# A change to a kernel

A Trainium2 kernel in raw Bass. Each change is traced through the code before it is run; then its result is given, and at the end why.

## The inputs

From the reference program:

~~~python
kernel_name = 'mk_seq_postln_d1_jaxref_r8_e687d2'
_drawn_inputs = setup_inputs
def setup_inputs(seed: int=0):
    np.random.seed(seed)
    _w = jnp.asarray
    def _L0_attn_setup():
        import jax, jax.numpy as jnp
        import numpy as np
        DIM = 128
        HEADS = 16
        HEAD_DIM = DIM // HEADS
        FEAT = 32
        B, N = (4, 512)
        def _elu1(x):
            return jnp.where(x > 0, x + 1.0, jnp.exp(x))
        key = jax.random.key(seed)
        k_x, k_qkv, k_proj, k_wo, k_bo = jax.random.split(key, 5)
        x = jax.random.normal(k_x, (B, N, DIM), dtype=jnp.float32)
        w_qkv = jax.random.normal(k_qkv, (DIM, 3 * DIM), dtype=jnp.float32) * (1.0 / np.sqrt(DIM))
        proj_matrix = jax.random.normal(k_proj, (HEADS, HEAD_DIM, FEAT), dtype=jnp.float32) * (1.0 / np.sqrt(HEAD_DIM))
        w_out = jax.random.normal(k_wo, (DIM, DIM), dtype=jnp.float32) * (1.0 / np.sqrt(DIM))
        b_out = jax.random.normal(k_bo, (DIM,), dtype=jnp.float32) * 0.01
        return {'x': x, 'w_qkv': w_qkv, 'proj_matrix': proj_matrix, 'w_out': w_out, 'b_out': b_out}
    _L0_attn_in = _L0_attn_setup()
    def _L0_ffn_setup():
        import jax, jax.numpy as jnp
        import numpy as np
        B, S, H, F, E = (4, 256, 128, 512, 8)
        key = jax.random.key(seed)
        ks = jax.random.split(key, 8)
        s = 1.0 / np.sqrt(H)
        sf = 1.0 / np.sqrt(F)
        return {'x': jax.random.normal(ks[0], (B, S, H), jnp.float32), 'wr': jax.random.uniform(ks[1], (H, E), jnp.float32, -s, s), 'br': jax.random.uniform(ks[2], (E,), jnp.float32, -s, s), 'w1': jax.random.uniform(ks[3], (E, H, F), jnp.float32, -s, s), 'b1': jax.random.uniform(ks[4], (E, F), jnp.float32, -s, s), 'w2': jax.random.uniform(ks[5], (E, F, H), jnp.float32, -sf, sf), 'b2': jax.random.uniform(ks[6], (E, H), jnp.float32, -sf, sf)}
    _L0_ffn_in = _L0_ffn_setup()
    _d = {'L0_attn_x': _L0_attn_in['x'], 'L0_attn_w_qkv': _L0_attn_in['w_qkv'], 'L0_attn_proj_matrix': _L0_attn_in['proj_matrix'], 'L0_attn_w_out': _L0_attn_in['w_out'], 'L0_attn_b_out': _L0_attn_in['b_out'], 'L0_ffn_wr': _L0_ffn_in['wr'], 'L0_ffn_br': _L0_ffn_in['br'], 'L0_ffn_w1': _L0_ffn_in['w1'], 'L0_ffn_b1': _L0_ffn_in['b1'], 'L0_ffn_w2': _L0_ffn_in['w2'], 'L0_ffn_b2': _L0_ffn_in['b2']}
    _x0 = _d['L0_attn_x']
    _d['L0_attn_x'] = jax.random.normal(jax.random.fold_in(jax.random.key(seed), 1), (4, 1024, 128), dtype=_x0.dtype)
    del _x0
    return _d
def setup_inputs(seed=0):
    import zlib
    import numpy as np
    out = dict(_drawn_inputs(seed))
    spreads = {}
    factors = {'L0_ffn_b1': 3.144}
    for name, (base, spread) in spreads.items():
        noise = np.random.default_rng([zlib.crc32(name.encode()), seed]).standard_normal(out[name].shape)
        drawn = base * np.exp(spread * noise) if base else spread * noise
        out[name] = jnp.asarray(drawn.astype(out[name].dtype))
    for name, factor in factors.items():
        out[name] = (out[name] * factor).astype(out[name].dtype)
    return out
~~~

## The kernel

This version passes the check below. Parts that the changes do not touch are left out, as marked.

~~~python
from contextlib import ExitStack
import concourse.bass as bass
from concourse import mybir
F32 = mybir.dt.float32
F32R = mybir.dt.float32r
BF16 = mybir.dt.bfloat16
I32 = mybir.dt.int32
U32 = mybir.dt.uint32
ALU = mybir.AluOpType
ACT = mybir.ActivationFunctionType
AX = mybir.AxisListType
ENG = mybir.EngineType
P = 128
LN_EPS = 1e-5
DEN_EPS = 1e-8
def build(nc, x, w_qkv, proj, w_out, b_out, wr, br, w1, b1, w2, b2, out):
    B, N, D = x.shape
    H, HD, F = proj.shape
    E, _, FF = w1.shape
    T = B * N // P
    TB = N // P
    GT = 4
    G = T // GT
    NF = H * F
    C = NF // P
    HC = H // C
    CD = HC * HD
    FC = FF // P
    NT = T + E - 1
    CAP = B * N + P
# ... lines 31 to 34 left out
    out_rows = out.rearrange("b n d -> (b n) d")
    x_groups = x_rows.rearrange("(g i p) d -> g p i d", i=GT, p=P)
    sorted_rows = nc.dram_tensor("sorted_rows", [E * CAP, RW], F32, kind="Internal").ap()
    ctx = ExitStack()
    with ctx:
        def sb(name, shape, dt=F32):
            return ctx.enter_context(nc.sbuf_tensor(name, shape, dt))
        def sem(name):
            return ctx.enter_context(nc.semaphore(name))
        pair = [ctx.enter_context(nc.psum_tensor(f"pair{i}", [P, 1024], F32)) for i in range(3)]
        bank = [pair[i // 2][:, (i % 2) * 512:(i % 2 + 1) * 512] for i in range(6)]
        bank += [ctx.enter_context(nc.psum_tensor(f"bank{i}", [P, 512], F32)) for i in range(6, 8)]
        ident = sb("ident", [P, P])
        before = sb("before", [P, P], BF16)
# ... lines 49 to 55 left out
        wkv_part = sb("wkv_part", [P, 2, NF + D], F32R)
        block_mask = sb("block_mask", [P, 2 * D])
        ones_kv = sb("ones_kv", [P, CD])
        den_eps = sb("den_eps", [P, 1])
        zero = sb("zero", [P, 1])
        wout_sb = sb("wout_sb", [P, D])
# ... lines 62 to 71 stand in the diff
        VB = 4
        xr = sb("xr", [P, 2, GT, D])
        xT_all = sb("xT_all", [P, 2, T * P], F32R)
        kfeat = sb("kfeat", [P, 2, NF])
        vals = sb("vals", [P, VB, D])
        kvT = sb("kvT", [P, 2 * D])
        kv_diag = sb("kv_diag", [P, B * 2 * D])
        QB = 3
        XR = 4
        xg = sb("xg", [P, 2, GT, D])
        qexp = sb("qexp", [P, QB, 512])
        qfeat = sb("qfeat", [P, 2, C, 512])
# ... lines 84 to 113 left out
        tile_no = sb("tile_no", [1, NT])
        past = sb("past", [1, NT, E - 1])
        past_jump = sb("past_jump", [1, NT, E - 1])
        t_expert = sb("t_expert", [1, NT])
        t_jump = sb("t_jump", [1, NT])
        t_row = sb("t_row", [1, NT])
# ... lines 120 to 143 stand in the diff
        w_turned = sem("w_turned")
        w_turn_kept = sem("w_turn_kept")
        proj_ready = sem("proj_ready")
        w_feat_pre = sem("w_feat_pre")
        w_high = sem("w_high")
        w_low = sem("w_low")
        x_loaded = [sem("x_loaded0"), sem("x_loaded1")]
        x_turned = sem("x_turned")
# ... lines 152 to 170 left out
        attn_pre = sem("attn_pre")
# ... lines 172 to 193 left out
        row_ready = sem("row_ready")
        pick_ready = sem("pick_ready")
        next_ready = sem("next_ready")
        dest_ready = sem("dest_ready")
        scattered = [sem(f"scattered{i}") for i in range(XR)]
        tab_step = sem("tab_step")
# ... lines 200 to 214 stand in the diff
        ve3_ready = sem("ve3_ready")
# ... lines 216 to 222 stand in the diff
        def offset(eng, kind, table, t, most):
            if t == 0:
                eng.wait_ge(tab_step, TAB_A)
            if t == NA:
                eng.wait_ge(tab_step, TAB_A + TAB_B)
            return nc.values_load(table[0:1, t:t + 1], engines=(kind,), min_val=0, max_val=most,
                                  skip_runtime_bounds_check_because="made on the chip from counts that add up")
        def product(out, weights, moving, spans, stop=True):
            for w, m in ((0, 0), (0, 1), (1, 0)):
                for to, of in spans:
                    last = nc.tensor.matmul(out[:, to], weights[:, w, :], moving[:, m, of], start=(w + m == 0), stop=(w == 1))
            return last
        HALF = NF // 2
        kv_spans = [(slice(0, HALF), slice(0, HALF)), (slice(512, 512 + HALF + D), slice(HALF, NF + D))]
        keys = [pair[i][:, :].rearrange("p (a f) -> p a f", a=2)[:, :, 0:HALF] for i in range(3)]
        values = [pair[i][:, 512 + HALF:512 + HALF + D] for i in range(3)]
        kvT_part = [pair[i][:, HALF:512] for i in range(3)]
        kv_bank, xT_bank = bank[6], bank[7]
# ... lines 241 to 252 stand in the diff
        ORDER, t = [], -2
        for s in range(G + 4):
            ORDER.append(("group", s))
# ... lines 256 to 262 stand in the diff
        @block.sync
        def _(sp):
            sp.dma_start(wqkv_sb[:, :], w_qkv).then_inc(const_in, 16)
            sp.dma_start(proj_sb[:, :], proj.rearrange("h d f -> (h d) f")).then_inc(const_in, 16)
            sp.dma_start(xr[:, 0, :, :], x_groups[0]).then_inc(x_loaded[0], 16)
            sp.dma_start(xr[:, 1, :, :], x_groups[1]).then_inc(x_loaded[1], 16)
            sp.dma_start(wout_sb[:, :], w_out).then_inc(const_in, 16)
# ... lines 270 to 298 stand in the diff
                load_rows(t)
            sp.wait_ge(tab_step, TAB_A + 1)
            sp.wait_ge(pool_consts, 1)
            for e in range(E):
                at = sp.value_load(pad_at[0:1, e:e + 1], min_val=0, max_val=E * CAP - P)
                sp.dma_start(sorted_rows[bass.ds(at, P), :], pad_rows[:, :]).then_inc(padded, 16)
            sp.wait_ge(padded, 16 * E)
            for i in range(XR):
                sp.wait_ge(scattered[i], 16 * GT * G // XR)
# ... lines 308 to 310 left out
        def _(pool):
            g_ = nc.gpsimd
            g_.memset(ident[:, :], 1.0).then_inc(zeroed, 1)
            g_.memset(before[:, :], 1.0).then_inc(zeroed, 1)
            g_.memset(head_mask[:, :], 1.0).then_inc(zeroed, 1)
# ... lines 316 to 319 left out
            g_.memset(block_mask[:, :], 1.0).then_inc(zeroed, 1)
            g_.memset(onehot[:, :, :], 0.0)
            g_.memset(minus_half[:, :], -0.5)
            g_.memset(x1[:, :, :, :], 0.0).then_inc(zeroed, 1)
            g_.memset(pad_rows[:, :], 0.0).then_inc(zeroed, 1)
# ... lines 325 to 333 left out
            g_.affine_select(out=block_mask[:, :], in_=block_mask[:, :], compare_op=ALU.is_ge, fill=0.0, base=0,
                             pattern=[[0, 2 * C], [-F, HC], [0, HD]], channel_multiplier=1).then_inc(zeroed, 1)
            pool.wait_ge(zeroed, 8)
            g_.affine_select(out=head_mask[:, :], in_=head_mask[:, :], compare_op=ALU.is_ge, fill=0.0, base=HD - 1,
                             pattern=[[HD, H]], channel_multiplier=-1)
            g_.affine_select(out=block_mask[:, :], in_=block_mask[:, :], compare_op=ALU.is_ge, fill=0.0, base=F - 1,
                             pattern=[[0, 2 * C], [F, HC], [0, HD]], channel_multiplier=-1)
            g_.iota(expert_no[:, :], pattern=[[1, E]], base=0, channel_multiplier=0, allow_small_or_imprecise_dtypes=True)
            g_.iota(region[:, :], pattern=[[CAP, E]], base=0, channel_multiplier=0, allow_small_or_imprecise_dtypes=True)
# ... lines 343 to 355 stand in the diff
                    pool.wait_ge(const_in, 16 * 6)
                pool.wait_ge(xg_loaded[par], 16 * (g // 2 + 1))
                g_.tensor_tensor(xg[:, par, :, :], xg[:, par, :, :],
                                 bout_sb[:, :].unsqueeze(1).to_broadcast([P, GT, D]), ALU.add).then_inc(xb_done, 1)
            def inverse_deviation(g):
                par = g % 2
                pool.wait_ge(ve_ready, g + 1)
                reach(pool, x1_ready, g - 1)
                g_.tensor_tensor(rstd[:, par, :], var_eps[:, par, :], minus_half[:, :], ALU.pow).then_inc(rstd_ready, 1)
            def token_numbers(g):
                ring = g % XR
                if g >= XR:
                    pool.wait_ge(scattered[ring], 16 * GT * (g // XR))
                g_.iota(x1[:, ring, :, D:D + 1].bitcast(I32), pattern=[[P, GT], [0, 1]], base=g * GT * P,
                        channel_multiplier=1).then_inc(number_ready, 1)
            def scatter(g, tiles):
                ring = g % XR
# ... lines 373 to 375 left out
                for i in tiles:
                    g_.indirect_dma_start(out=sorted_rows, out_offset=bass.IndirectOffsetOnAxis(ap=dest[:, ring, i:i + 1], axis=0),
                                          in_=x1[:, ring, i, :], in_offset=None).then_inc(scattered[ring], 16)
            def group_step(s):
                if 0 <= s - 2 < G:
                    token_numbers(s - 2)
                    inverse_deviation(s - 2)
                if 0 <= s - 4 < G:
                    scatter(s - 4, range(GT))
# ... lines 385 to 402 stand in the diff
                else:
                    tile_step(s)
            for i in range(NY):
                pool.wait_ge(stored[i], 16 * len(range(i, NT, NY)))
        @block.tensor
        def _(pe):
            mm = nc.tensor.matmul
            pe.wait_ge(pool_consts, 1)
# ... lines 411 to 416 stand in the diff
                mm(bank[1 + i][:, :], wT[:, i, :], proj_diag[:, :, :].rearrange("p h f -> p (h f)"),
                   start=True, stop=True).then_inc(w_feat_pre, 1)
            pe.wait_ge(w_high, 3)
            pe.wait_ge(w_low, 3)
            def turn(t):
                b = t // TB
                pe.wait_ge(x_loaded[(t // GT) % 2], 16 * (b + 1))
                reach(pe, xT_low, t)
                nc.tensor.transpose(xT_bank[:, 0:P], xr[:, (t // GT) % 2, t % GT, :], ident[:, :]).then_inc(x_turned, 1)
            def keys_values(t):
# ... lines 427 to 430 left out
                product(pair[t % 3], xT_all[:, :, t * P:(t + 1) * P], wkv_part, kv_spans).then_inc(kv_pre, 1)
            def add_kv(t):
# ... lines 433 to 437 left out
                for a in range(2):
                    for k in range(C):
                        heads = slice(k * CD, (k + 1) * CD)
                        last = mm(kv_bank[heads, a * P:(a + 1) * P], ones_kv[:, :] if a else vals[:, t % VB, heads],
                                  kfeat[:, t % 2, k * P:(k + 1) * P],
                                  start=(t % TB == 0 and a == 0), stop=(t % TB == TB - 1), skip_group_check=True)
                last.then_inc(kv_added, 1)
            def turn_kv(b):
                pe.wait_ge(kvT_kept, b + 1)
                pe.wait_ge(k_done, min((b + 1) * TB + 2, T))
                for a in range(2):
                    last = nc.tensor.transpose(kvT_part[kvT_pair(b)][:, a * P:(a + 1) * P], kvT[:, a * P:(a + 1) * P], ident[:, :])
                last.then_inc(kvT_turned, 1)
# ... lines 451 to 459 left out
            def q_chunk(g, k):
                n = g * C + k
                reach(pe, q_done, n - QB + 1)
                product(q_bank[n % QB], wq_part[:, :, k * P:(k + 1) * P], xT_all[:, :, g * 512:(g + 1) * 512],
                        [(slice(0, 512), slice(0, 512))]).then_inc(q_pre, 1)
            def attend(g):
# ... lines 466 to 469 left out
                for a in range(2):
                    for k in range(C):
                        heads = slice(k * CD, (k + 1) * CD)
                        at = (b * 2 + a) * D + k * CD
                        last = mm((den_bank, num_bank)[a == 0][heads, :], kv_diag[:, at:at + CD], qfeat[:, g % 2, k, :],
                                  start=True, stop=True, skip_group_check=True)
                last.then_inc(attn_pre, 1)
            def project(g):
                pe.wait_ge(attnT_ready, g + 1)
                reach(pe, res_ready, g)
                for i in range(GT):
                    last = mm(o_bank[:, i * P:(i + 1) * P], attnT[:, g % 2, i * P:(i + 1) * P], wout_sb[:, :],
                              start=True, stop=True)
                last.then_inc(out_pre, 1)
            def turn_x1(g):
                pe.wait_ge(x1_ready, g + 1)
                reach(pe, x1T_ready, g)
                for i in range(GT):
                    last = nc.tensor.transpose(t2_bank[:, i * P:(i + 1) * P], x1[:, g % XR, i, 0:D], ident[:, :])
                last.then_inc(x1_turned, 1)
            def scores(g):
                pe.wait_ge(x1T_ready, g + 1)
                reach(pe, next_ready, g)
                for i in range(GT):
                    last = mm(s_bank[:, i * E:(i + 1) * E], x1T[:, g % 2, i * P:(i + 1) * P], wr_sb[:, :],
                              start=True, stop=True)
                last.then_inc(score_pre, 1)
            def ranks(g):
# ... lines 498 to 500 left out
                for i in range(GT):
                    last = mm(s_bank[:, 64 + (i + 1) * E:64 + (GT + 1) * E], ones_bf[:, :],
                              onehot[:, i:i + 1, :].to_broadcast([P, GT - i, E]), start=False, stop=(i == GT - 1))
                last.then_inc(rank_pre, 1)
            def group_step(s):
# ... lines 506 to 514 left out
                if 0 <= s - 2 < G:
                    project(s - 2)
                if 0 <= s - 1 < G:
                    attend(s - 1)
                if 0 <= s - 3 < G:
                    scores(s - 3)
                if s < G:
                    q_chunk(s, 3)
            w_at = {}
# ... lines 524 to 555 stand in the diff
                    turn(s + 2)
                if 0 <= s + 1 < NT:
                    up(s + 1)
# ... lines 559 to 567 stand in the diff
                else:
                    tile_step(s)
        @block.scalar
        def _(act):
            a_ = nc.scalar
            a_.preload_act_table_set("natural_log_exp_and_others")
            act.wait_ge(w_turned, 2)
            a_.copy(wT[:, :, :].rearrange("p a b -> p (a b)"), bank[0][:, 0:2 * P]).then_inc(w_turn_kept, 1)
            a_.copy(wkv_part[:, 0, NF:NF + D], wqkv_sb[:, 2 * D:3 * D]).then_inc(w_high, 1)
            for i in (1, 0):
                act.wait_ge(w_feat_pre, 2 - i)
                a_.copy((wq_part, wkv_part)[i][:, 0, 0:NF], bank[1 + i][:, :]).then_inc(w_high, 1)
            act.wait_ge(pool_consts, 1)
            def keep_xT(t):
                act.wait_ge(x_turned, t + 1)
                a_.copy(xT_all[:, 0, t * P:(t + 1) * P], xT_bank[:, 0:P]).then_inc(xT_high, 1)
            def exp_keys(t):
# ... lines 585 to 587 left out
                if t % 2:
                    a_.activation(e, keys[t % 3], ACT.Relu, bias=zero[:, :], scale=-1.0).then_inc(k_neg, 1)
                    act.wait_ge(k_neg, t // 2 + 1)
                    a_.activation(kexp[:, t % 3, :], kexp[:, t % 3, :], ACT.Exp, bias=zero[:, :], scale=-1.0).then_inc(k_exp, 1)
                else:
                    a_.activation(e, keys[t % 3], ACT.Exp).then_inc(k_exp, 1)
            def keep_values(t):
                reach(act, kv_added, t - VB + 1)
                a_.copy(vals[:, t % VB, :], values[t % 3]).then_inc(v_ready, 1)
            def keep_kvT(b):
                act.wait_ge(kv_added, (b + 1) * TB)
                reach(act, kvT_turned, b)
                a_.copy(kvT[:, :], kv_bank[:, 0:2 * P]).then_inc(kvT_kept, 1)
# ... lines 601 to 608 left out
            def exp_q(g, k):
# ... lines 610 to 612 left out
                if k in BY_RELU:
                    a_.activation(qexp[:, n % QB, :], q_bank[n % QB][:, :], ACT.Relu, bias=zero[:, :], scale=-1.0).then_inc(q_neg, 1)
                    act.wait_ge(q_neg, g * len(BY_RELU) + BY_RELU.index(k) + 1)
                    a_.activation(qexp[:, n % QB, :], qexp[:, n % QB, :], ACT.Exp, bias=zero[:, :], scale=-1.0).then_inc(q_exp, 1)
                else:
                    a_.activation(qexp[:, n % QB, :], q_bank[n % QB][:, :], ACT.Exp).then_inc(q_exp, 1)
            def inverse(g):
                act.wait_ge(attn_pre, g + 1)
                reach(act, rden_ready, g - 1)
                a_.activation(den_inv[:, g % 2, :], den_bank[:, :], ACT.Ln, bias=den_eps[:, :]).then_inc(log_ready, 1)
                act.wait_ge(log_ready, g + 1)
                a_.activation(den_inv[:, g % 2, :], den_inv[:, g % 2, :], ACT.Exp, bias=zero[:, :], scale=-1.0).then_inc(inv_ready, 1)
            def layer_norm(g):
                par = g % 2
                act.wait_ge(shift_ready, g + 1)
                act.wait_ge(number_ready, g + 1)
                for i in range(GT):
                    last = a_.activation(x1[:, g % XR, i, 0:D], res[:, par, i, :], ACT.Identity,
                                         bias=shift[:, par, i:i + 1], scale=rstd[:, par, i:i + 1])
                last.then_inc(x1_ready, 1)
            def keep_x1T(g):
                act.wait_ge(x1_turned, g + 1)
                reach(act, score_pre, g - 1)
                a_.copy(x1T[:, g % 2, :], t2_bank[:, :]).then_inc(x1T_ready, 1)
            def group_step(s):
# ... lines 638 to 640 left out
                if 0 <= s - 3 < G:
                    keep_x1T(s - 3)
                if s < G:
                    exp_q(s, 2)
                if 0 <= s - 1 < G:
                    inverse(s - 1)
                if s < G:
# ... lines 648 to 671 stand in the diff
                else:
                    tile_step(s)
        @block.vector
        def _(dve):
            v = nc.vector
            dve.wait_ge(pool_consts, 1)
# ... lines 678 to 683 stand in the diff
            for i in (1, 0):
                dve.wait_ge(w_high, 3 - i)
                part = (wq_part, wkv_part)[i]
                v.tensor_tensor(part[:, 1, 0:NF], bank[1 + i][:, :], part[:, 0, 0:NF].bitcast(F32), ALU.subtract).then_inc(w_low, 1)
            def low_part(t):
                dve.wait_ge(xT_high, t + 1)
                v.tensor_tensor(xT_all[:, 1, t * P:(t + 1) * P], xT_bank[:, 0:P], xT_all[:, 0, t * P:(t + 1) * P].bitcast(F32),
                                ALU.subtract).then_inc(xT_low, 1)
            def features(t):
# ... lines 693 to 702 left out
                if t % 2:
                    v.scalar_tensor_tensor(f, k, 0.0, e, ALU.max, ALU.add).then_inc(k_done, 1)
                else:
                    v.scalar_tensor_tensor(f, k, 1.0, e, ALU.add, ALU.max).then_inc(k_done, 1)
            def keep_kv(b):
                dve.wait_ge(kvT_turned, b + 1)
                v.tensor_tensor(kv_diag[:, b * 2 * D:(b + 1) * 2 * D], kvT_part[kvT_pair(b)], block_mask[:, :],
                                ALU.mult).then_inc(kv_kept, 1)
# ... lines 711 to 716 left out
            def q_features(g, k):
# ... lines 718 to 720 left out
                if k in BY_RELU:
                    v.scalar_tensor_tensor(qfeat[:, g % 2, k, :], q_bank[n % QB][:, :], 0.0, qexp[:, n % QB, :],
                                           ALU.max, ALU.add).then_inc(q_done, 1)
                else:
                    v.tensor_scalar(qexp[:, n % QB, :], qexp[:, n % QB, :], 1.0, None, ALU.min).then_inc(q_min, 1)
                    dve.wait_ge(q_min, g * (C - len(BY_RELU)) + k // 2 + 1)
                    v.scalar_tensor_tensor(qfeat[:, g % 2, k, :], q_bank[n % QB][:, :], 1.0, qexp[:, n % QB, :],
                                           ALU.add, ALU.max).then_inc(q_done, 1)
            def normalise_attn(g):
                dve.wait_ge(inv_ready, g + 1)
                v.scalar_tensor_tensor(newton[:, :], den_bank[:, :], DEN_EPS, den_inv[:, g % 2, :],
                                       ALU.add, ALU.mult).then_inc(newton_ready, 1)
                dve.wait_ge(newton_ready, g + 1)
                v.scalar_tensor_tensor(newton[:, :], newton[:, :], 2.0, den_inv[:, g % 2, :],
                                       ALU.subtract, ALU.mult).then_inc(rden_ready, 1)
                dve.wait_ge(rden_ready, g + 1)
                reach(dve, out_pre, g - 1)
                v.scalar_tensor_tensor(attnT[:, g % 2, :], num_bank[:, :], -1.0, newton[:, :],
                                       ALU.mult, ALU.mult).then_inc(attnT_ready, 1)
            def residual(g):
                par = g % 2
# ... lines 742 to 744 left out
                v.tensor_tensor(res[:, par, :, :], o_bank[:, :].rearrange("p (i d) -> p i d", i=GT), xg[:, par, :, :],
                                ALU.add).then_inc(res_ready, 1)
                dve.wait_ge(res_ready, g + 1)
                for i in range(GT):
                    last = v.bn_stats(stats[:, i, :], res[:, par, i, :])
                last.then_inc(stats_ready, 1)
                dve.wait_ge(stats_ready, g + 1)
                for i in range(GT):
                    last = v.bn_aggr(mean_var[:, par, i, :], stats[:, i, :])
                last.then_inc(mv_ready, 1)
                dve.wait_ge(mv_ready, g + 1)
                v.tensor_scalar(var_eps[:, par, :], mean_var[:, par, :, 1], LN_EPS, None, ALU.add).then_inc(ve_ready, 1)
            def shift_of(g):
                par = g % 2
                dve.wait_ge(rstd_ready, g + 1)
                reach(dve, x1_ready, g - 1)
                v.scalar_tensor_tensor(shift[:, par, :], mean_var[:, par, :, 0], -1.0, rstd[:, par, :],
                                       ALU.mult, ALU.mult).then_inc(shift_ready, 1)
            def route(g):
                dve.wait_ge(score_pre, g + 1)
                v.tensor_tensor(score[:, :, :], s_bank[:, 0:GT * E].rearrange("p (i e) -> p i e", e=E),
                                br_sb[:, :].unsqueeze(1).to_broadcast([P, GT, E]), ALU.add).then_inc(score_ready, 1)
                dve.wait_ge(score_ready, g + 1)
                for i in range(GT):
                    last = v.max(top[:, i, :], score[:, i, :])
                last.then_inc(top_ready, 1)
                dve.wait_ge(top_ready, g + 1)
                for i in range(GT):
                    last = v.max_index(top_at[:, i, :], top[:, i, :], score[:, i, :])
                last.then_inc(top_at_ready, 1)
                dve.wait_ge(top_at_ready, g + 1)
                v.tensor_tensor(onehot[:, 0:GT, :], expert_no[:, :].unsqueeze(1).to_broadcast([P, GT, E]),
                                top_at[:, :, 0:1].to_broadcast([P, GT, E]), ALU.is_equal).then_inc(onehot_ready, 1)
            def rows(g):
                ring = g % XR
# ... lines 780 to 783 left out
                v.tensor_tensor(row_of[:, :, :], slots[:, 0:GT, :], next_row[:, :].unsqueeze(1).to_broadcast([P, GT, E]),
                                ALU.add).then_inc(row_ready, 1)
                dve.wait_ge(row_ready, g + 1)
                v.tensor_tensor(next_row[:, :], slots[:, GT, :], next_row[:, :], ALU.add).then_inc(next_ready, 1)
                v.tensor_tensor(row_pick[:, :, :], row_of[:, :, :], onehot[:, 0:GT, :], ALU.mult).then_inc(pick_ready, 1)
                dve.wait_ge(pick_ready, g + 1)
                if g >= XR:
                    dve.wait_ge(scattered[ring], 16 * GT * (g // XR))
                with nc.allow_low_precision(reason="row numbers are exact integers"):
                    v.tensor_reduce(dest[:, ring, :], row_pick[:, :, :], AX.X, ALU.add).then_inc(dest_ready, 1)
# ... lines 794 to 811 left out
            def then(ins):
                done[0] += 1
                ins.then_inc(tab_step, 1)
                dve.wait_ge(tab_step, done[0])
# ... lines 816 to 820 left out
            def experts_of_tiles(lo, hi):
                tiles, n = slice(lo, hi), hi - lo
                then(v.tensor_tensor(past[:, tiles, :], tile_no[:, tiles].unsqueeze(2).to_broadcast([1, n, E - 1]),
                                     tiles_end[:, 1:E].unsqueeze(1).to_broadcast([1, n, E - 1]), ALU.is_ge))
                then(v.tensor_reduce(t_expert[:, tiles], past[:, tiles, :], AX.X, ALU.add))
                then(v.tensor_tensor(past_jump[:, tiles, :], past[:, tiles, :],
                                     jump[:, :].unsqueeze(1).to_broadcast([1, n, E - 1]), ALU.mult))
                then(v.tensor_reduce(t_jump[:, tiles], past_jump[:, tiles, :], AX.X, ALU.add))
                then(v.scalar_tensor_tensor(t_row[:, tiles], tile_no[:, tiles], float(P), t_jump[:, tiles], ALU.mult, ALU.add))
# ... lines 830 to 836 stand in the diff
                then(v.tensor_tensor_scan(tiles_end[:, 1:E + 1], ones_e[:, :], tiles_f[:, :], 0.0, ALU.mult, ALU.add))
                then(v.tensor_scalar(tiles_end[:, :], tiles_end[:, :], float(NA), None, ALU.min))
                then(v.tensor_tensor(first_tiles[:, :], tiles_end[:, 1:E + 1], tiles_end[:, 0:E], ALU.subtract))
                then(v.tensor_scalar(jump[:, :], first_tiles[:, 0:E - 1], -float(P), float(CAP), ALU.mult, ALU.add))
                experts_of_tiles(0, NA)
                then(v.tensor_copy(row_tab[:, 0:NA], t_row[:, 0:NA]))
                weights_of_tiles(0, NA)
                assert done[0] == TAB_A
            def last_tables_counts():
                dve.wait_ge(next_ready, G)
                then(v.tensor_copy(pad_at[:, :], next_row[0:1, :]))
                tiles_of_experts(P - 1)
                then(v.tensor_tensor(left[:, :], tiles_f[:, :], first_tiles[:, :], ALU.subtract))
                then(v.tensor_tensor_scan(tiles_end[:, 1:E + 1], ones_e[:, :], left[:, :], float(NA), ALU.mult, ALU.add))
                then(v.tensor_tensor(kept[:, :], tiles_f[:, 0:E - 1], first_tiles[:, 1:E], ALU.subtract))
            def last_tables_experts():
                then(v.tensor_scalar(jump[:, :], kept[:, :], -float(P), float(CAP), ALU.mult, ALU.add))
                then(v.tensor_scalar(base[:, :], first_tiles[:, 0:1], -float(NA), float(P), ALU.add, ALU.mult))
                experts_of_tiles(NA, NT)
            def last_tables_rows():
                then(v.tensor_scalar(row_tab[:, NA:NT], t_row[:, NA:NT], base[:, :], next_row[0:1, E - 1:E], ALU.add, ALU.min))
# ... lines 858 to 897 stand in the diff
                    if s == GA + 3:
                        first_tables()
                else:
                    tile_step(s)
                    if s in MORE_TABLES:
                        (last_tables_counts, last_tables_experts, last_tables_rows)[s - MORE_TABLES[0]]()
# ... lines 904 to 924 left out
~~~

## The check

Each version is built for the chip and then run in the instruction-level simulator with its race detector on. The run must end, and the outputs must be finite and agree with the reference within bounds. A version can fail by a data race, a semaphore race, a deadlock, NaN or inf, wrong values, a read of memory that it has not written, or a refusal by the build. The simulator fills memory that was never written with NaN and refuses most reads of bytes that still belong to an earlier tile.

## Change 1, to the kernel above

~~~diff
--- before.py
+++ after.py
@@ -62,10 +62,12 @@
         bout_sb = sb("bout_sb", [P, D])
         wr_sb = sb("wr_sb", [P, E])
         br_sb = sb("br_sb", [P, E])
-        w1_raw = sb("w1_raw", [P, 2, FF])
-        w1_part = sb("w1_part", [P, 2, E * FF], F32R)
+        WB = 6
+        w1_slot = sb("w1_slot", [P, WB, FF])
         w2_sb = sb("w2_sb", [P, E * FF])
-        b12_sb = sb("b12_sb", [P, E * (FF + D)])
+        b1_rows = sb("b1_rows", [E * FC, P])
+        b1_cols = sb("b1_cols", [P, E * FC])
+        b2_sb = sb("b2_sb", [P, E * D])
         minus_half = sb("minus_half", [P, GT])
         expert_no = sb("expert_no", [P, E])
         region = sb("region", [P, E])
@@ -120,24 +122,27 @@
         pad_at = sb("pad_at", [1, E], I32)
         row_tab = sb("row_tab", [1, NT], I32)
         w_tab = sb("w_tab", [1, NT], I32)
+        c_tab = sb("c_tab", [1, NT], I32)
         b_tab = sb("b_tab", [1, NT], I32)
         pad_rows = sb("pad_rows", [P, RW])
         XS = 12
         NY = 4
         xs = sb("xs", [P, XS, RW])
-        xsT = sb("xsT", [P, 2, 2, P], F32R)
-        res3 = sb("res3", [P, 2, D])
+        RB = 4
+        NP = (NT + 1) // 2
+        xsT = sb("xsT", [P, 2, P])
+        res3 = sb("res3", [P, RB, D])
         stats3 = sb("stats3", [P, 6])
-        mv3 = sb("mv3", [P, 2, 2])
-        ve3 = sb("ve3", [P, 2, 1])
-        rstd3 = sb("rstd3", [P, 2, 1])
-        shift3 = sb("shift3", [P, 2, 1])
+        mv3 = sb("mv3", [P, RB, 2])
+        ve3 = sb("ve3", [P, 2, 2])
+        rstd3 = sb("rstd3", [P, 2, 2])
         yx = sb("yx", [P, 2, D])
         y = sb("y", [P, NY, D])
         const_in = sem("const_in")
-        w1_loaded = [sem("w1_loaded0"), sem("w1_loaded1")]
-        w1_high = sem("w1_high")
-        w1_ready = sem("w1_ready")
+        w1_loaded = [sem(f"w1_loaded{i}") for i in range(WB)]
+        b1_in = sem("b1_in")
+        b1_turned = sem("b1_turned")
+        b1_ready = sem("b1_ready")
         ffn_in = sem("ffn_in")
         zeroed = sem("zeroed")
         pool_consts = sem("pool_consts")
@@ -200,15 +205,11 @@
         padded = sem("padded")
         xs_loaded = [sem(f"xs_loaded{i}") for i in range(XS)]
         xs_turned = sem("xs_turned")
-        xsT_high = sem("xsT_high")
-        xsT_low = sem("xsT_low")
+        xsT_ready = sem("xsT_ready")
         hid_pre = sem("hid_pre")
-        hid_ready = sem("hid_ready")
-        hid_turned = sem("hid_turned")
         hT_ready = sem("hT_ready")
         y_pre = sem("y_pre")
         yx_ready = sem("yx_ready")
-        shift3_ready = sem("shift3_ready")
         res3_ready = sem("res3_ready")
         stats3_ready = sem("stats3_ready")
         mv3_ready = sem("mv3_ready")
@@ -216,7 +217,7 @@
         rstd3_ready = sem("rstd3_ready")
         y_ready = sem("y_ready")
         stored = [sem(f"stored{i}") for i in range(NY)]
-        TAB_A, TAB_B = 16, 18
+        TAB_A, TAB_B = 17, 19
         def reach(eng, s, count):
             if not isinstance(count, int) or count > 0:
                 eng.wait_ge(s, count)
@@ -241,12 +242,12 @@
         def kvT_pair(b):
             return ((b + 1) * TB + 4) % 3 if b < B - 1 else 2
         kexp = qexp
-        hid, hT = qfeat[:, 0, 0:2, :], qfeat[:, 0, 2:4, :]
+        hT = qfeat[:, 0, 2:4, :]
         q_bank = [bank[0], bank[1], bank[2]]
         num_bank, den_bank = bank[3], bank[4]
         o_bank, t2_bank, s_bank = bank[5], bank[6], bank[7]
         BY_RELU = (0, 2)
-        xs_bank, h_bank, hT_bank, y_bank = bank[0], [bank[1], bank[2]], bank[3], bank[4]
+        xs_bank, h_bank, y_bank = bank[0], [bank[1], bank[2]], bank[4]
         GA = 5
         NA = -((E * (P - 1) - GA * GT * P) // P)
         TILE_STEPS_AFTER = {G + 1: 4, G + 2: 4}
@@ -256,7 +257,7 @@
             for _ in range(TILE_STEPS_AFTER.get(s, 0)):
                 ORDER.append(("tile", t))
                 t += 1
-        ORDER += [("tile", i) for i in range(t, NT + 2)]
+        ORDER += [("tile", i) for i in range(t, NT + 3)]
         MORE_TABLES = range(t, t + 3)
         assert 0 < NA < NT and t + 4 < NA
         block = ctx.enter_context(nc.Block())
@@ -270,29 +271,28 @@
             sp.dma_start(bout_sb[:, :], b_out.rearrange("(a d) -> a d", a=1).to_broadcast([P, D])).then_inc(const_in, 16)
             sp.dma_start(wr_sb[:, :], wr).then_inc(const_in, 16)
             sp.dma_start(br_sb[:, :], br.rearrange("(a d) -> a d", a=1).to_broadcast([P, E])).then_inc(const_in, 16)
-            w1_rows = w1.rearrange("e h f -> (e h) f")
-            for i in range(2, max(G, E + 2)):
-                if i < G:
-                    sp.wait_ge(x_turned, (i - 1) * GT)
-                    sp.dma_start(xr[:, i % 2, :, :], x_groups[i]).then_inc(x_loaded[i % 2], 16)
-                if i - 2 < E:
-                    e = i - 2
-                    reach(sp, w1_ready, e - 1)
-                    sp.dma_start(w1_raw[:, e % 2, :], w1_rows[e * P:(e + 1) * P, :]).then_inc(w1_loaded[e % 2], 16)
+            sp.dma_start(b1_rows[:, :], b1.rearrange("e (c p) -> (e c) p", p=P)).then_inc(b1_in, 16)
+            for i in range(2, G):
+                sp.wait_ge(x_turned, (i - 1) * GT)
+                sp.dma_start(xr[:, i % 2, :, :], x_groups[i]).then_inc(x_loaded[i % 2], 16)
             sp.dma_start(w2_sb[:, :].rearrange("p (e c h) -> p e c h", e=E, c=FC),
                          w2.rearrange("e (c p) h -> p e c h", p=P)).then_inc(ffn_in, 16)
-            b12 = b12_sb[:, :].rearrange("p (e f) -> p e f", e=E)
-            sp.dma_start(b12[:, :, 0:FF], b1.unsqueeze(0).to_broadcast([P, E, FF])).then_inc(ffn_in, 16)
-            sp.dma_start(b12[:, :, FF:FF + D], b2.unsqueeze(0).to_broadcast([P, E, D])).then_inc(ffn_in, 16)
+            sp.dma_start(b2_sb[:, :].rearrange("p (e f) -> p e f", e=E),
+                         b2.unsqueeze(0).to_broadcast([P, E, D])).then_inc(ffn_in, 16)
             for g in range(G):
                 reach(sp, res_ready, g - 1)
                 sp.dma_start(xg[:, g % 2, :, :], x_groups[g]).then_inc(xg_loaded[g % 2], 16)
+            w1_pieces = w1.rearrange("e h (c d) -> (e h c) d", d=P)
             def load_rows(t):
                 reach(sp, xs_turned, t - XS + 1)
                 if t >= XS:
                     sp.wait_ge(stored[t % NY], 16 * ((t - XS) // NY + 1))
                 at = offset(sp, ENG.SP, row_tab, t, E * CAP - P)
                 sp.dma_start(xs[:, t % XS, :], sorted_rows[bass.ds(at, P), :]).then_inc(xs_loaded[t % XS], 16)
+                reach(sp, hid_pre, FC * (t - WB + 1))
+                at = offset(sp, ENG.SP, w_tab, t, (E - 1) * FF)
+                sp.dma_start(w1_slot[:, t % WB, :], w1_pieces[bass.ds(at, FF), :].rearrange("(p c) d -> p (c d)", c=FC)
+                             ).then_inc(w1_loaded[t % WB], 16)
             for i in range(XR):
                 sp.wait_ge(scattered[i], 16 * GT * len(range(i, GA, XR)))
             for t in range(NA):
@@ -343,13 +343,6 @@
             g_.iota(next_row[:, :], pattern=[[CAP, E]], base=0, channel_multiplier=0, allow_small_or_imprecise_dtypes=True)
             g_.iota(tile_no[:, :], pattern=[[1, NT]], base=0, channel_multiplier=0, allow_small_or_imprecise_dtypes=True)
             g_.iota(pad_rows[:, D:D + 1].bitcast(I32), pattern=[[0, 1]], base=NO_TOKEN, channel_multiplier=0).then_inc(pool_consts, 1)
-            for e in range(E):
-                units = slice(e * FF, (e + 1) * FF)
-                pool.wait_ge(w1_loaded[e % 2], 16 * (e // 2 + 1))
-                g_.tensor_copy(w1_part[:, 0, units], w1_raw[:, e % 2, :]).then_inc(w1_high, 1)
-                pool.wait_ge(w1_high, e + 1)
-                g_.tensor_tensor(w1_part[:, 1, units], w1_raw[:, e % 2, :], w1_part[:, 0, units].bitcast(F32),
-                                 ALU.subtract).then_inc(w1_ready, 1)
             def residual_base(g):
                 par = g % 2
                 if g == 0:
@@ -385,18 +378,21 @@
                 if s < G:
                     residual_base(s)
             last_token = pool.to_reg(B * N - 1)
+            def inverse_deviations(j):
+                n = min(2, NT - 2 * j)
+                pool.wait_ge(ve3_ready, j + 1)
+                reach(pool, y_ready, 2 * (j - 1))
+                g_.tensor_tensor(rstd3[:, j % 2, 0:n], ve3[:, j % 2, 0:n], minus_half[:, 0:n], ALU.pow).then_inc(rstd3_ready, 1)
+            def store(t):
+                pool.wait_ge(y_ready, t + 1)
+                g_.indirect_dma_start(out=out_rows, out_offset=bass.IndirectOffsetOnAxis(ap=xs[:, t % XS, D:D + 1].bitcast(I32), axis=0),
+                                      in_=y[:, t % NY, :], in_offset=None, bounds_check=last_token,
+                                      oob_is_err=False).then_inc(stored[t % NY], 16)
             def tile_step(s):
-                if 0 <= s - 1 < NT:
-                    t = s - 1
-                    pool.wait_ge(ve3_ready, t + 1)
-                    reach(pool, y_ready, t - 1)
-                    g_.tensor_tensor(rstd3[:, t % 2, :], ve3[:, t % 2, :], minus_half[:, 0:1], ALU.pow).then_inc(rstd3_ready, 1)
-                if s >= 2:
-                    t = s - 2
-                    pool.wait_ge(y_ready, t + 1)
-                    g_.indirect_dma_start(out=out_rows, out_offset=bass.IndirectOffsetOnAxis(ap=xs[:, t % XS, D:D + 1].bitcast(I32), axis=0),
-                                          in_=y[:, t % NY, :], in_offset=None, bounds_check=last_token,
-                                          oob_is_err=False).then_inc(stored[t % NY], 16)
+                if 0 <= s < NT and (s % 2 == 1 or s == NT - 1):
+                    inverse_deviations(s // 2)
+                if 0 <= s - 3 < NT:
+                    store(s - 3)
             for kind, s in ORDER:
                 if kind == "group":
                     group_step(s)
@@ -411,6 +407,8 @@
             pe.wait_ge(const_in, 16 * 6)
             for i in range(2):
                 nc.tensor.transpose(bank[0][:, i * P:(i + 1) * P], wqkv_sb[:, i * D:(i + 1) * D], ident[:, :]).then_inc(w_turned, 1)
+            pe.wait_ge(b1_in, 16)
+            nc.tensor.transpose(bank[3][:, 0:E * FC], b1_rows[:, :], ident[0:E * FC, 0:E * FC]).then_inc(b1_turned, 1)
             pe.wait_ge(w_turn_kept, 1)
             pe.wait_ge(proj_ready, 1)
             for i in (1, 0):
@@ -524,32 +522,26 @@
             def weights_of(t):
                 w_at[t] = offset(pe, ENG.PE, w_tab, t, (E - 1) * FF)
                 if t == 0:
-                    pe.wait_ge(ffn_in, 16 * 3)
-                    pe.wait_ge(w1_ready, E)
-                    pe.wait_ge(w1_high, E)
+                    pe.wait_ge(ffn_in, 16 * 2)
             def turn(t):
                 pe.wait_ge(xs_loaded[t % XS], 16 * (t // XS + 1))
-                reach(pe, xsT_low, t)
+                reach(pe, xsT_ready, t)
                 nc.tensor.transpose(xs_bank[:, 0:P], xs[:, t % XS, 0:D], ident[:, :]).then_inc(xs_turned, 1)
             def up(t):
-                pe.wait_ge(xsT_high, t + 1)
-                pe.wait_ge(xsT_low, t + 1)
-                reach(pe, hid_ready, t - 1)
-                product(h_bank[t % 2], xsT[:, t % 2, :, :], w1_part, [(slice(0, FF), bass.ds(w_at[t], FF))]).then_inc(hid_pre, 1)
-            def turn_hidden(t):
-                pe.wait_ge(hid_ready, t + 1)
-                reach(pe, hT_ready, t)
+                pe.wait_ge(xsT_ready, t + 1)
+                pe.wait_ge(w1_loaded[t % WB], 16 * (t // WB + 1))
+                reach(pe, hT_ready, FC * (t - 1))
+                for k in range(FC):
+                    mm(h_bank[t % 2][:, k * P:(k + 1) * P], w1_slot[:, t % WB, k * P:(k + 1) * P], xsT[:, t % 2, :],
+                       start=True, stop=True).then_inc(hid_pre, 1)
+            def down(t):
                 if t == 0:
                     pe.wait_ge(attnT_ready, G)
+                reach(pe, yx_ready, t - 1)
                 for k in range(FC):
-                    last = nc.tensor.transpose(hT_bank[:, k * P:(k + 1) * P], hid[:, t % 2, k * P:(k + 1) * P], ident[:, :])
-                last.then_inc(hid_turned, 1)
-            def down(t):
-                pe.wait_ge(hT_ready, t + 1)
-                reach(pe, yx_ready, t)
-                for k in range(FC):
-                    last = mm(y_bank[:, 0:D], hT[:, t % 2, k * P:(k + 1) * P], w2_sb[:, bass.ds(w_at[t] + k * D, D)],
-                              start=(k == 0), stop=(k == FC - 1))
+                    pe.wait_ge(hT_ready, FC * t + k + 1)
+                    last = mm(y_bank[:, (t % 2) * D:(t % 2 + 1) * D], hT[:, t % 2, k * P:(k + 1) * P],
+                              w2_sb[:, bass.ds(w_at[t] + k * D, D)], start=(k == 0), stop=(k == FC - 1))
                 last.then_inc(y_pre, 1)
             def tile_step(s):
                 if s + 2 < NT:
@@ -559,9 +551,7 @@
                 if s + 2 < NT:
                     weights_of(s + 2)
                 if 0 <= s < NT:
-                    turn_hidden(s)
-                if 0 <= s - 1 < NT:
-                    down(s - 1)
+                    down(s)
             for kind, s in ORDER:
                 if kind == "group":
                     group_step(s)
@@ -648,24 +638,24 @@
                     exp_q(s, 3)
                 if 0 <= s - 2 < G:
                     layer_norm(s - 2)
+            c_at = {}
             def tile_step(s):
                 if s + 2 < NT:
                     t = s + 2
                     act.wait_ge(xs_turned, t + 1)
-                    reach(act, hid_pre, t - 1)
-                    a_.copy(xsT[:, t % 2, 0, :], xs_bank[:, 0:P]).then_inc(xsT_high, 1)
-                if 0 <= s < NT:
-                    t = s
-                    act.wait_ge(hid_turned, t + 1)
+                    reach(act, hid_pre, FC * (t - 1))
+                    a_.copy(xsT[:, t % 2, :], xs_bank[:, 0:P]).then_inc(xsT_ready, 1)
+                    c_at[t] = offset(act, ENG.Activation, c_tab, t, (E - 1) * FC)
+                if 0 <= s + 1 < NT:
+                    t = s + 1
+                    if t == 0:
+                        act.wait_ge(b1_ready, 1)
+                        act.wait_ge(attn_pre, G)
                     reach(act, y_pre, t - 1)
-                    a_.activation(hT[:, t % 2, :], hT_bank[:, :], ACT.Gelu).then_inc(hT_ready, 1)
-                if s >= 2:
-                    t = s - 2
-                    act.wait_ge(shift3_ready, t + 1)
-                    if t >= NY:
-                        act.wait_ge(stored[t % NY], 16 * (t // NY))
-                    a_.activation(y[:, t % NY, :], res3[:, t % 2, :], ACT.Identity, bias=shift3[:, t % 2, :],
-                                  scale=rstd3[:, t % 2, :]).then_inc(y_ready, 1)
+                    for k in range(FC):
+                        act.wait_ge(hid_pre, FC * t + k + 1)
+                        a_.activation(hT[:, t % 2, k * P:(k + 1) * P], h_bank[t % 2][:, k * P:(k + 1) * P], ACT.Gelu,
+                                      bias=b1_cols[:, bass.ds(c_at[t] + k, 1)]).then_inc(hT_ready, 1)
             for kind, s in ORDER:
                 if kind == "group":
                     group_step(s)
@@ -678,6 +668,8 @@
             dve.wait_ge(const_in, 16 * 6)
             v.tensor_tensor(proj_diag[:, :, :], proj_sb[:, :].unsqueeze(1).to_broadcast([P, H, F]),
                             head_mask[:, :].unsqueeze(2).to_broadcast([P, H, F]), ALU.mult).then_inc(proj_ready, 1)
+            dve.wait_ge(b1_turned, 1)
+            v.tensor_copy(b1_cols[:, :], bank[3][:, 0:E * FC]).then_inc(b1_ready, 1)
             dve.wait_ge(w_high, 1)
             v.tensor_tensor(wkv_part[:, 1, NF:NF + D], wqkv_sb[:, 2 * D:3 * D], wkv_part[:, 0, NF:NF + D].bitcast(F32),
                             ALU.subtract).then_inc(w_low, 1)
@@ -830,7 +822,8 @@
             def weights_of_tiles(lo, hi):
                 tiles = slice(lo, hi)
                 then(v.tensor_scalar(w_tab[:, tiles], t_expert[:, tiles], float(FF), None, ALU.mult))
-                then(v.tensor_scalar(b_tab[:, tiles], t_expert[:, tiles], float(FF + D), None, ALU.mult))
+                then(v.tensor_scalar(b_tab[:, tiles], t_expert[:, tiles], float(D), None, ALU.mult))
+                then(v.tensor_scalar(c_tab[:, tiles], t_expert[:, tiles], float(FC), None, ALU.mult))
             def first_tables():
                 dve.wait_ge(next_ready, GA)
                 tiles_of_experts(0)
@@ -858,40 +851,40 @@
                 weights_of_tiles(NA, NT)
                 assert done[0] == TAB_A + TAB_B
             b_at = {}
+            def residual_of_tile(t):
+                par, ring = t % 2, t % RB
+                dve.wait_ge(y_pre, t + 1)
+                v.tensor_tensor(yx[:, par, :], y_bank[:, par * D:(par + 1) * D], xs[:, t % XS, 0:D], ALU.add).then_inc(yx_ready, 1)
+                dve.wait_ge(yx_ready, t + 1)
+                v.tensor_tensor(res3[:, ring, :], yx[:, par, :], b2_sb[:, bass.ds(b_at[t], D)], ALU.add).then_inc(res3_ready, 1)
+                dve.wait_ge(res3_ready, t + 1)
+                v.bn_stats(stats3[:, :], res3[:, ring, :]).then_inc(stats3_ready, 1)
+                dve.wait_ge(stats3_ready, t + 1)
+                v.bn_aggr(mv3[:, ring, :], stats3[:, :]).then_inc(mv3_ready, 1)
+                if par or t == NT - 1:
+                    j, n = t // 2, par + 1
+                    dve.wait_ge(mv3_ready, t + 1)
+                    reach(dve, rstd3_ready, j - 1)
+                    v.tensor_scalar(ve3[:, j % 2, 0:n], mv3[:, ring + 1 - n:ring + 1, 1], LN_EPS, None, ALU.add).then_inc(ve3_ready, 1)
+            def normalise_tile(t):
+                ring = t % RB
+                dve.wait_ge(rstd3_ready, t // 2 + 1)
+                if t >= NY:
+                    dve.wait_ge(stored[t % NY], 16 * (t // NY))
+                v.tensor_scalar(y[:, t % NY, :], res3[:, ring, :], mv3[:, ring, 0:1], rstd3[:, t // 2 % 2, t % 2:t % 2 + 1],
+                                ALU.subtract, ALU.mult).then_inc(y_ready, 1)
             def tile_step(s):
                 if s + 2 < NT:
-                    t = s + 2
-                    dve.wait_ge(xsT_high, t + 1)
-                    reach(dve, hid_pre, t - 1)
-                    v.tensor_tensor(xsT[:, t % 2, 1, :], xs_bank[:, 0:P], xsT[:, t % 2, 0, :].bitcast(F32),
-                                    ALU.subtract).then_inc(xsT_low, 1)
-                if 0 <= s + 1 < NT:
-                    t = s + 1
-                    dve.wait_ge(hid_pre, t + 1)
-                    reach(dve, hid_turned, t - 1)
-                    v.tensor_tensor(hid[:, t % 2, :], h_bank[t % 2][:, :], b12_sb[:, bass.ds(b_at[t], FF)], ALU.add).then_inc(hid_ready, 1)
-                if s + 2 < NT:
                     if s + 2 == 0:
-                        dve.wait_ge(ffn_in, 16 * 3)
-                    b_at[s + 2] = offset(dve, ENG.DVE, b_tab, s + 2, (E - 1) * (FF + D))
-                if 0 <= s - 2 < NT:
-                    t = s - 2
-                    dve.wait_ge(rstd3_ready, t + 1)
-                    v.scalar_tensor_tensor(shift3[:, t % 2, :], mv3[:, t % 2, 0:1], -1.0, rstd3[:, t % 2, :],
-                                           ALU.mult, ALU.mult).then_inc(shift3_ready, 1)
-                if 0 <= s - 1 < NT:
-                    t, par = s - 1, (s - 1) % 2
-                    dve.wait_ge(y_pre, t + 1)
-                    v.tensor_tensor(yx[:, par, :], y_bank[:, 0:D], xs[:, t % XS, 0:D], ALU.add).then_inc(yx_ready, 1)
-                    dve.wait_ge(yx_ready, t + 1)
-                    reach(dve, y_ready, t - 1)
-                    v.tensor_tensor(res3[:, par, :], yx[:, par, :], b12_sb[:, bass.ds(b_at[t] + FF, D)], ALU.add).then_inc(res3_ready, 1)
-                    dve.wait_ge(res3_ready, t + 1)
-                    v.bn_stats(stats3[:, :], res3[:, par, :]).then_inc(stats3_ready, 1)
-                    dve.wait_ge(stats3_ready, t + 1)
-                    v.bn_aggr(mv3[:, par, :], stats3[:, :]).then_inc(mv3_ready, 1)
-                    dve.wait_ge(mv3_ready, t + 1)
-                    v.tensor_scalar(ve3[:, par, :], mv3[:, par, 1:2], LN_EPS, None, ALU.add).then_inc(ve3_ready, 1)
+                        dve.wait_ge(ffn_in, 16 * 2)
+                    b_at[s + 2] = offset(dve, ENG.DVE, b_tab, s + 2, (E - 1) * D)
+                if 0 <= s < NT:
+                    residual_of_tile(s)
+                if 2 <= s < NT and s % 2 == 0:
+                    normalise_tile(s - 2)
+                    normalise_tile(s - 1)
+                if s == NT:
+                    normalise_tile(s - 1)
             for kind, s in ORDER:
                 if kind == "group":
                     group_step(s)
~~~

### Trace

1. Hunks in order.
- SBUF: `w1_raw`, `w1_part`, `b12_sb` go; `w1_slot` [P,6,512], `b1_rows` [32,128], `b1_cols` [P,32], `b2_sb` come.
- `c_tab`; `xsT` becomes plain fp32 [P,2,P]; `res3`, `mv3` get ring RB=4; `ve3`, `rstd3` hold pairs; six `w1_loaded`, `b1_in`, `b1_turned`, `b1_ready`.
- `xsT_ready` replaces `xsT_high`/`xsT_low`; `hid_ready`, `hid_turned`, `shift3_ready` go.
- `TAB_A, TAB_B = 17, 19`.
- `hid`, `hT_bank` go; `y_bank` stays bank[4].
- ORDER runs tile steps up to NT+2.
- SP: b1 load, `ffn_in` total 32, w1 loaded per tile in `load_rows`.
- Pool: w1 split removed; `inverse_deviations(j)` per pair, `store(s-3)`.
- PE: b1 transpose into bank[3]; `up` is four matmuls, each incrementing `hid_pre`; `down(s)` writes one half of `y_bank`.
- ACT: `xsT` copy, Gelu per chunk with bias from `b1_cols`; the normalisation leaves ACT.
- DVE: `b1_cols` copy, `c_tab`, `residual_of_tile`, `normalise_tile`.

2. Numbers. T=32, G=8, E=8, FF=512, FC=4, NT=39, NA = ceil((2560−1016)/128) = 13. Tile steps −2..1 follow group step 9, steps 2..5 follow group step 10, and steps 6..41 follow group step 11. MORE_TABLES is 6..8.

3. Table counts. `weights_of_tiles` gains one `then` and is called once per table set: 16→17 and 18→19. `pad_at` is still step TAB_A+1, as SP expects. ACT reads `c_tab` through `offset`, which waits on `tab_step` at t=0 and t=13. Consistent.

4. w1 slices. `w1_pieces` row index is e·512 + h·4 + c; `w_tab` = e·512, so rows at..at+511 regrouped `(p c)` put row h of expert e on partition h. The slot guard `hid_pre >= 4(t-5)` at t=6 is 4, all of `up(0)`, which last read slot 0. PE waits `16*(t//6+1)` on that slot's own semaphore. Can SP stall? `load_rows(6)` needs `up(0)`, which needs only loads 0; no cycle. `load_rows(12)` needs `stored[0]>=16`, issued in Pool step 3, after `normalise_tile(0)` in DVE step 2. That closes.

5. b1 path. The transpose of `b1_rows` [32,128] with `ident[0:32,0:32]` gives bank[3][:,0:32], column e·4+c; ACT's bias column is `c_at[t]+k` = e·4+k, matching hidden units on partitions. DVE waits `b1_turned`; ACT waits `b1_ready` at t=0. bank[3] is half of pair[1], first rewritten by `keys_values(1)` after PE's `w_low >= 3`, which DVE raises after its copy in queue order. Harmless.

6. The end of the loop: `y_ready` counts. `normalise_tile` runs for s even, 2≤s<39: s=2..38 gives tiles 0..37, and s=39 gives tile 38. Total 39. Pool's `inverse_deviations` runs at s=1,3,…,37 (j=0..18) and s=38 (j=19, n=1). DVE's `ve3_ready` increments at odd t and t=38: 20 in all. `normalise_tile(38)` needs `rstd3_ready>=20`, reached; `store(38)` at s=41 lies within `range(t, NT+3)`. Counts agree.

7. `rstd3` reuse. j=2 overwrites `rstd3[:,0]`, read by tiles 0 and 1; it waits `y_ready>=2`. `ve3[:,j%2]` waits `rstd3_ready>=j-1`. `res3` slot t%4 is rewritten by DVE two steps after DVE's own read, with semaphore waits between. `normalise_tile(4)` in step 6 needs `stored[0]>=16` from Pool step 3. No cycle here.

8. `h_bank[t%2]`: PE writes against ACT reads. In `up(t)` PE issues four matmuls into columns 0:128, 128:256, 256:384, 384:512 of one bank, all 128 partitions, each `.then_inc(hid_pre, 1)`. ACT does `act.wait_ge(hid_pre, FC * t + k + 1)` and then reads chunk k. For t=0: bank[1], matmul k=0 completes, `hid_pre`=1, ACT starts Gelu on bank[1][:,0:128]. Matmuls k=1,2,3 write bank[1][:,128:512]. Does anything make them wait for that Gelu, or the Gelu wait for them? PE's only ACT wait in `up` is `reach(pe, hT_ready, FC * (t - 1))`, placed before the loop, which concerns tile t−2. ACT's k=0 read waits for count 1 only. ACT's earlier waits at t=0 (`b1_ready`, `attn_pre >= G`) come from PE work issued before `up(0)`; `xs_turned >= 2` in the same step comes from `turn(1)`, issued before `up(0)`. For t=5 (bank[2]) the k=0 read waits `hid_pre>=21` while matmuls 22..24 remain unordered; t=38 is alike. The Trainium skill, "PSUM — Partial Sum Buffer", states that two engines on the same bank and quadrant collide even at disjoint columns, and that PSUM must be guarded by bank rather than by address. The old code incremented `hid_pre` once after the whole product. This is an unordered TensorE write against a ScalarE read in one bank, on every tile.

9. `y_bank` halves. `down(t)` writes bank[4][:, (t%2)·128 …] after `reach(pe, yx_ready, t - 1)`; before the change the count was t. For t=1 the count is 0, so no wait: PE writes columns 128:256 while DVE's `yx` add for tile 0 may read columns 0:128 of the same bank. PE's other waits before `down(1)` are on ACT and DMA semaphores, none tied to `yx_ready`. The data survives `start=True`, since only bits are cleared, but the bank is shared without order: a second conflict of the same kind, met one step later.

10. `hT` in `qfeat[:,0,2:4]`. ACT's first write waits `attn_pre >= G`, so the last attention read is complete; slot reuse waits `y_pre >= t-1`, tile t−2's `down`. `down(0)` keeps `attnT_ready >= G` before overwriting `den_bank`. These close.

11. `xsT`. ACT's copy waits `hid_pre >= 4(t-1)`, all of `up(t-2)`; `turn(t)` waits `xsT_ready >= t`. `xs` reuse is guarded by `stored`, which follows DVE's read through `y_ready`. Ordered.

12. Build. SBUF shrinks: 32+4+20 KiB leave, about 17 KiB arrive. The moving `w2_sb` slice with a register offset is unchanged; `w1_slot` is stationary at a static address. A register-offset bias on ACT is new; the Trainium skill does not say whether it is refused. The two pointer scalars in `normalise_tile` are both fp32.

13. Weighing. Counts, tables and the loop end agree, so no deadlock or wrong values are expected from them. Steps 8 and 9 show unordered same-bank accesses by two engines, present in the synchronisation on every schedule; step 8 is met first, at tile 0 on bank[1], between the Gelu of chunk 0 and matmul k=1. A build refusal over the dynamic bias is possible but unsupported by any printed line. The forecast is a PSUM bank conflict reported as a data race.

Verdict before the run: it fails with a data race (chance of passing: 10 in 100).

### Result

The version failed with a data race.

~~~text
PsumBankConflict: PSUM bank conflict (core 0): Activation READ(pair0) and the earlier PE WRITE(pair0) both use PSUM bank 1, partitions 0-31, and nothing orders them: the earlier instruction is PE instruction #777 and engine Activation is only synchronized with PE instructions through #774.
Prior Instruction I-2423 :  PE Matmult out=[dt.float32@pair0_set+896:[[1024, 128], [1, 128]]] in=[dt.float32@xsT_set:[[256, 128], [1, 128]], dt.float32@w1_slot_set+384:[[3072, 128], [1, 128]]] start_tensor_calc=True stop_tensor_calc=True tile_size=(128, 128) tile_position=(0, 0)  update:S[hid_pre]++1
Current Instruction I-4666 : ACT Activation out=[dt.float32@qfeat_set+1024:[[4096, 128], [1, 128]]] in=[dt.float32@pair0_set+512:[[1024, 128], [1, 128]], dt.float32@b1_cols_set:R[Activation_tmp_4664][[32, 128], [1, 1]], 1, 0] func=ActivationFunctionType.Gelu  update:S[hT_ready]++1
~~~

## Trying a fix

Step 8 found this: Gelu of chunk 0 reads bank 1 (`pair0_set+512`), ordered only through PE #774, while #777 writes chunk 3 (`+896`). ACT must wait for all four matmuls. Step 9's shared `y_bank` needs alternating banks; bank[3] is free once `attnT_ready` reaches G.

~~~diff
--- before.py
+++ after.py
@@ -248,5 +248,5 @@
         o_bank, t2_bank, s_bank = bank[5], bank[6], bank[7]
         BY_RELU = (0, 2)
-        xs_bank, h_bank, y_bank = bank[0], [bank[1], bank[2]], bank[4]
+        xs_bank, h_bank, y_bank = bank[0], [bank[1], bank[2]], [bank[3], bank[4]]
         GA = 5
         NA = -((E * (P - 1) - GA * GT * P) // P)
@@ -541,5 +541,5 @@
                 for k in range(FC):
                     pe.wait_ge(hT_ready, FC * t + k + 1)
-                    last = mm(y_bank[:, (t % 2) * D:(t % 2 + 1) * D], hT[:, t % 2, k * P:(k + 1) * P],
+                    last = mm(y_bank[t % 2][:, 0:D], hT[:, t % 2, k * P:(k + 1) * P],
                               w2_sb[:, bass.ds(w_at[t] + k * D, D)], start=(k == 0), stop=(k == FC - 1))
                 last.then_inc(y_pre, 1)
@@ -653,6 +653,6 @@
                         act.wait_ge(attn_pre, G)
                     reach(act, y_pre, t - 1)
+                    act.wait_ge(hid_pre, FC * (t + 1))
                     for k in range(FC):
-                        act.wait_ge(hid_pre, FC * t + k + 1)
                         a_.activation(hT[:, t % 2, k * P:(k + 1) * P], h_bank[t % 2][:, k * P:(k + 1) * P], ACT.Gelu,
                                       bias=b1_cols[:, bass.ds(c_at[t] + k, 1)]).then_inc(hT_ready, 1)
@@ -855,5 +855,5 @@
                 par, ring = t % 2, t % RB
                 dve.wait_ge(y_pre, t + 1)
-                v.tensor_tensor(yx[:, par, :], y_bank[:, par * D:(par + 1) * D], xs[:, t % XS, 0:D], ALU.add).then_inc(yx_ready, 1)
+                v.tensor_tensor(yx[:, par, :], y_bank[par][:, 0:D], xs[:, t % XS, 0:D], ALU.add).then_inc(yx_ready, 1)
                 dve.wait_ge(yx_ready, t + 1)
                 v.tensor_tensor(res3[:, ring, :], yx[:, par, :], b2_sb[:, bass.ds(b_at[t], D)], ALU.add).then_inc(res3_ready, 1)
~~~

Gelu starts after all four writes of its bank, and `up(t)` already waits for tile t-2's Gelus. With two output banks, `yx_ready >= t-1` orders the reuse by `down(t)`. The up product of tile t needs no Gelu of tile t, so no wait cycle appears, and no space is added. What remains is a hidden fault in the fp32 path, dynamic bias, or paired normalisation; their counts and reuse waits close in the printed code. Chance of passing: 84 in 100.

The patched version passed the check.

The run confirms that the patch cures the reported conflict, and no second fault showed; the patched version was not run on a chip. It gives up the overlap of a tile's Gelus with that tile's own later `up` matmuls, and spends bank[3] on the output. The `y_bank` hunks were not run alone, so that fault rests on the code. No other printed place needs mending for it.

## Why change 1 failed

The rule that decides both places comes from the Trainium skill, "PSUM — Partial Sum Buffer": two engines on one bank and quadrant collide even at disjoint columns, so PSUM is guarded by bank. Before the change `hid_pre` rose once, on the last matmul of `product`, and `down(t)` waited `yx_ready >= t`. On a chip, an overlap would raise `PSUM_COLLISION` and could return wrong reads (not run).

The trace in hindsight. Step 8 decided it: tile 0, bank[1], Gelu of chunk 0. Step 13 named matmul k=1; the message names k=3, equally unordered. Step 8 is false in one detail: `hT_ready` is not PE's only ACT wait in `up`, since `pe.wait_ge(xsT_ready, t + 1)` also waits on ACT. That wait too stands before the loop, so the conclusion holds. Step 9 has two slips that leave its finding intact: before `down(1)` PE also waits on DVE's `tab_step` and `attnT_ready`, neither tied to `yx_ready`, and `down(1)` in tile step 1 comes two steps after the Gelu of tile 0 in step −1, not one. Step 4 is too narrow in saying that `up(0)` needs only the loads of tile 0: PE's queue has `turn(1)` before it, which waits for the rows of tile 1. SP issues those before `load_rows(6)`, so no cycle arises. Step 7's "two steps" for `res3` holds for even tiles only. An odd tile is normalised three steps before its slot is rewritten, and DVE's semaphore waits still stand between.

Step 9's second fault, `y_bank` halves under `yx_ready >= t-1`, was not reported and not run alone. The patched version lacks it, since tiles alternate between bank[3] and bank[4].

Step 12's doubt is settled for the build: I-4666 carries the register-offset bias, and the patched version keeps it. Step 3 leaned on asserts and partly left-out table lines; step 8's "before `up(0)`" for `attn_pre` rested on ORDER.

To carry over. When a per-tile semaphore on a PSUM producer is split into per-chunk increments, or a bank is split into halves to relax a wait, check whether two engines can access the same bank and quadrant at once: the reader may start while the other engine still writes, as with `h_bank`, or the writer may start while the other engine still reads, as with `y_bank`. Disjoint columns do not make that safe.
